# A change to a kernel

A Trainium2 kernel in raw Bass. Each change is traced through the code before it is run; then its result is given, and at the end why.

## The inputs

The reference program's inputs, by name, type and shape:

~~~text
L0_attn_x: float32 [1, 2048, 512]
L0_attn_w_qkv: float32 [512, 1536]
L0_attn_w_out: float32 [512, 512]
L0_attn_q_gain: float32 [16]
L0_ffn_gate_w: float32 [512, 8]
L0_ffn_w_gate: float32 [8, 512, 352]
L0_ffn_w_up: float32 [8, 512, 352]
L0_ffn_w_down: float32 [8, 352, 512]
L0_ffn_sw_gate: float32 [512, 704]
L0_ffn_sw_up: float32 [512, 704]
L0_ffn_sw_down: float32 [704, 512]
~~~

## The kernel

This version passes the check below. Parts that the changes do not touch are left out, as marked.

~~~python
from contextlib import ExitStack
import numpy as np
import concourse.bass as bass
import concourse.mybir as mybir
F32 = mybir.dt.float32
F32R = mybir.dt.float32r
BF16 = mybir.dt.bfloat16
I32 = mybir.dt.int32
U32 = mybir.dt.uint32
ALU = mybir.AluOpType
ACT = mybir.ActivationFunctionType
AX = mybir.AxisListType.X
P = 128
T, D = 2048, 512
NT, KC = T // P, D // P
HEADS, HD = 16, 32
HG = 4
NG = HEADS // HG
CH = 512
NC, TPC = T // CH, CH // P
E, TOPK, FH, FS = 8, 2, 352, 704
MAX_TILES = TOPK * T // P + E - 1
# ... lines 23 to 44 left out
ADDING = [i for i in range(NC) if any(n not in DIRECT for n in range(STEP_AT[i], STEP_AT[i + 1]))]
# ... lines 46 to 49 left out
def work_at(table, slot, g):
    if table is TURN_AT and isinstance(g, int) and g == 0 and slot == 0:
        for which in range(2):
            yield 0, 1, which
    for (c, part), at in table.items():
# ... lines 55 to 60 left out
def build(nc, x, w_qkv, w_out, q_gain, gate_w, w_gate, w_up, w_down, sw_gate, sw_up, sw_down,
          rope_cos, rope_sin, numbers, out):
    with ExitStack() as ctx:
        def sem(name):
            return ctx.enter_context(nc.semaphore(name))
        BASE = -(-nc.sbuf_base // 32) * 32
        TOP = 229344
        def at(name, offset, shape, dt):
            size = int(np.prod(shape[1:])) * (2 if dt == BF16 else 4)
            assert BASE + offset + size <= TOP, (name, offset, size)
            return nc.alloc_sbuf_tensor_at(name, shape, dt, offset=BASE + offset)
# ... lines 72 to 79 left out
        x_in = at("x_in", 135168, [P, 4, D], F32)
# ... lines 81 to 107 left out
        bank = [ctx.enter_context(nc.psum_tensor(f"bank{n}", [P, CH], F32)) for n in range(4)]
        y_ps, sums_ps, qkv_ps, turn_ps = bank
# ... lines 110 to 131 left out
        x1 = at("x1", 65536, [P, NT, D], F32)
        x_res = at("x_res", 193536, [P, 4, D], F32)
        rows = at("rows", 106496, [P, 4, D], F32)
        y_raw = at("y_raw", 114688, [P, 4, NG, P], F32)
        wo_l = at("wo_l", 122880, [P, NG, D], F32R)
        gw_raw = at("gw_raw", 131072, [P, KC, E], F32)
        gw_split = at("gw_split", 131200, [P, KC, 2 * E], F32R)
        wo_raw = at("wo_raw", 176128, [P, NG, D], F32)
        wo_h = at("wo_h", 185344, [P, NG, D], F32R)
# ... lines 141 to 143 left out
        x_first = [at(f"x_first{n}", 16384 + 8192 * (n // 2) + 4096 + 2048 * (n % 2), [P, D], F32) for n in range(TPC)]
        GATE, UP, DOWN = 0, 2 * KC * FH, 4 * KC * FH
        SLOT = 4 * KC * FH + 6 * D
# ... lines 147 to 151 left out
        stage = at("stage", 201728, [P, 2, D], F32)
        R0 = 179200
        logits = at("logits", R0, [P, NT, E], F32)
        shares = at("shares", R0 + 512, [P, NT, E], F32)
        top_values = at("top_values", R0 + 1024, [P, NT, E], F32)
        top_index = at("top_index", R0 + 1536, [P, NT, E], U32)
        ended = at("ended", R0, [P, MAX_TILES, E - 1], F32)
        chosen = at("chosen", R0 + 2048, [P, TOPK, NT, E], F32)
        place = at("place", R0 + 3072, [P, NT, E], F32)
        total = at("total", R0 + 3584, [P, NT, E], F32)
        before = at("before", R0 + 4096, [P, 2, NT, E], F32)
        product = at("product", R0 + 5120, [P, NT, E], F32)
        chosen_b = at("chosen_b", R0 + 5632, [P, NT, E], BF16)
        row_max = at("row_max", 205824, [P, NT], F32)
        row_sum = at("row_sum", 205888, [P, NT], F32)
        top_float = at("top_float", 205952, [P, NT, TOPK], F32)
        place_float = at("place_float", 206080, [P, TOPK, NT], F32)
        tiles_int = at("tiles_int", 206208, [P, E], I32)
        tiles_of = at("tiles_of", 206240, [P, E], F32)
        tile_end = at("tile_end", 206272, [P, 2, E], F32)
        tile_start = at("tile_start", 206336, [P, E], F32)
        tile_expert = at("tile_expert", 206368, [P, MAX_TILES], F32)
        weight = at("weight", 206528, [P, TOPK, NT], F32)
        x_tile = at("x_tile", 185344, [P, 2, D], F32)
        xt_h = at("xt_h", 189440, [P, KC, P], F32R)
        xt_l = at("xt_l", 191488, [P, KC, P], F32R)
        silu_t = at("silu_t", 193536, [P, FH], F32)
        hidden = at("hidden", 194944, [P, FH], F32)
# ... lines 180 to 186 stand in the diff
        rstd = at("rstd", 207520, [P, TPC], F32)
        mean_over = at("mean_over", 207584, [P, TPC], F32)
        ln_work = at("ln_work", 207552, [P, TPC], F32)
        place_int = at("place_int", 210784, [P, TOPK, NT], I32)
        tile_slot = at("tile_slot", 210912, [P, MAX_TILES], I32)
        tile_needs = at("tile_needs", 211072, [P, MAX_TILES], I32)
        tile_numbers = at("tile_numbers", 211392, [P, MAX_TILES], F32)
        tri_b = at("tri_b", 211584, [P, P], BF16)
        ones_b = at("ones_b", 211840, [P, P], BF16)
        start_int = at("start_int", 212096, [P, E], I32)
        zeros = at("zeros", 159744, [P, D], F32)
        HC = [(0, P), (P, P), (2 * P, FH - 2 * P)]
        xs_dram = nc.dram_tensor("x_sorted", [MAX_TILES * P, D], F32, kind="Internal").ap()
# ... lines 200 to 206 stand in the diff
        projected, res_added, ln_steps, x1_ready = sem("projected"), sem("res_added"), sem("ln_steps"), sem("x1_ready")
        x1_turned, x1T_high, x1T_low = sem("x1_turned"), sem("x1T_high"), sem("x1T_low")
        logits_done, router_steps, router_exp, tables_made = sem("logits_done"), sem("router_steps"), sem("router_exp"), sem("tables_made")
        counted = sem("counted")
        ffn_loaded = [sem(f"ffn_loaded{n}") for n in range(3)]
        ffn_high, ffn_low = sem("ffn_high"), sem("ffn_low")
# ... lines 213 to 219 stand in the diff
        tile_gated, tile_upped, tile_silu, tile_hidden = sem("tile_gated"), sem("tile_upped"), sem("tile_silu"), sem("tile_hidden")
# ... lines 221 to 227 stand in the diff
        out_rows = out.rearrange("b s d -> (b s) d")
        z_ps = [scores[:, 0, 0], scores[:, 0, 1]]
        x1T_ps = [bank[0][:], bank[1][:]]
        def y_of(t):
            return y_raw[:, t % 4] if t >= TPC else y_first[t][:]
        def x_of(t):
            return x_res[:, t % 4] if t >= TPC else x_first[t][:]
        logits_ps, counts_ps = turn_ps, qkv_ps
        gate_tile, up_tile, xt_ps, ht_ps, out_tile = scores[:, 0, 0], scores[:, 0, 1], scores[:, 1, 0], scores[:, 1, 1], bank[0]
        LOTS = E + 2
# ... lines 238 to 241 left out
        def weights_of(lot):
            if 0 < lot < LOTS - 1:
                return w_gate[lot - 1], w_up[lot - 1], w_down[lot - 1]
            half = slice(0, FH) if lot == 0 else slice(FH, FS)
            return sw_gate[:, half], sw_up[:, half], sw_down[half, :]
        def areas_of(lot, piece):
            slot, first = slot_of(lot), (GATE, UP, DOWN)[piece]
            n = KC * FH if piece < 2 else 3 * D
            r, full = FH - 2 * P, 2 * D
# ... lines 251 to 262 left out
        def load_piece(sp, lot, piece):
# ... lines 264 to 270 left out
            else:
                sp.dma_start(to[:, 0:2 * D].rearrange("p (k n) -> p k n", k=2), src[0:2 * P].rearrange("(k p) n -> p k n", p=P)).then_inc(ffn_loaded[piece], 16)
                sp.dma_start(to[0:FH - 2 * P, 2 * D:3 * D], src[2 * P:FH]).then_inc(ffn_loaded[piece], 16)
        def tail_sync(sp):
# ... lines 275 to 289 left out
            def store_half(t):
                sp.wait_ge(down_read, t + 1)
                sp.dma_start(half_dram[t * P:(t + 1) * P, :], stage[:, t % 2]).then_inc(half_stored[t % 2], 16)
            for t in range(TPC):
                store_half(t)
            sp.wait_ge(router_steps, R_STEPS)
            load_piece(sp, 1, 2)
            for t in range(TPC, 2 * TPC):
# ... lines 298 to 316 stand in the diff
                else:
                    sp.wait_ge(last_ready, t + 1 - (NT - TPC // 2))
                sp.dma_start(out_rows[t * P:(t + 1) * P, :], x1[:, t]).then_inc(out_stored, 16)
            sp.wait_ge(out_stored, 16 * NT)
        def tail_tensor(pe):
            pe.wait_ge(wo_high, 2)
# ... lines 323 to 341 left out
            pe.wait_ge(router_steps, R_STEPS)
            pe.wait_ge(product_done, 3 * NC)
            pe.wait_ge(down_read, NT)
            pe.sem_inc(tile_done, 1)
            each_tile(pe, pe_tile)
            pe_shared(pe, 1)
        def each_tile(engine, step):
            for j in range(3):
                step(engine, j, (j + 1) // 2, j % 2)
            pairs = (MAX_TILES - 7) // 2
# ... lines 352 to 354 left out
            for j in range(3 + 2 * pairs, MAX_TILES + 1):
                step(engine, j, (j + 1) // 2, j % 2)
        def is_tile(j):
            return not isinstance(j, int) or j < MAX_TILES
        def has_last(j):
            return not isinstance(j, int) or j > 0
        def has_next(j):
            return not isinstance(j, int) or j + 1 < MAX_TILES
        def pe_tile(pe, j, half, odd):
            if is_tile(j):
                needs = pe.value_load(tile_needs[0:1, bass.ds(j, 1)], min_val=1, max_val=PIECES * LOTS)
                slot = pe.value_load(tile_slot[0:1, bass.ds(j, 1)], min_val=0, max_val=1)
# ... lines 367 to 382 left out
            if has_next(j):
                turn_x_tile(pe, j + 1, half, 1 - odd)
            if has_last(j) and is_tile(j):
                pe_tile_down(pe, j)
        def pe_tile_down(pe, j):
            slot_before = pe.value_load(tile_slot[0:1, bass.ds(j - 1, 1)], min_val=0, max_val=1)
            pe.wait_ge(ht_high, j)
            pe.wait_ge(ht_low, j)
            if not isinstance(j, int) or j > 1:
                pe.wait_ge(tile_copied, j - 1)
            for m, (hs, low) in enumerate(((ht_h, 0), (ht_l, 0), (ht_h, 1))):
                for k, (k0, kn) in enumerate(HC):
                    mm = nc.tensor.matmul(out_tile[:], hs[0:kn, k, :], moving(slot_before, DOWN + (low * 3 + k) * D, D, kn),
                                          start=(m == 0 and k == 0), stop=(m == 2 and k == 2))
            mm.then_inc(tile_done, 1)
# ... lines 398 to 403 left out
        def turn_x_tile(pe, i, half, odd):
            if isinstance(i, int) and i < 2:
                pe.wait_ge(xs_first_loaded[i], 16)
            else:
                pe.wait_ge(xs_loaded[odd], 16 * half)
# ... lines 409 to 415 left out
        def pe_turn_x1(pe, s):
# ... lines 417 to 419 left out
            for k in range(KC):
                mm = nc.tensor.transpose(x1T_ps[s % 2][:, k * P:(k + 1) * P], x1[:, s, k * P:(k + 1) * P], ident[:])
            mm.then_inc(x1_turned, 1)
        def pe_logits(pe, s):
            pe.wait_ge(x1T_high, s + 1)
            pe.wait_ge(x1T_low, s + 1)
            first = 2 * E * s
            for m, (xs, n) in enumerate(((x1T_h, 2 * E), (x1T_l, E))):
# ... lines 428 to 430 left out
            mm.then_inc(logits_done, 1)
        def moving(slot, first, n, rows_=P):
            return ffn_w[0:rows_, bass.ds(slot, 1), first:first + n].rearrange("p a n -> p (a n)")
        def pe_shared(pe, half):
            lot = half * (LOTS - 1)
            slot = slot_of(lot)
            if half == 0:
# ... lines 438 to 440 left out
            for c in range(NC + 1):
                for hc, (h0, hn) in enumerate(HC):
                    b = half * NC + c
                    if c < NC:
                        n = b * 3 + hc
                        if n >= 2:
                            pe.wait_ge(product_done, n - 1)
                        for which, at_ in enumerate((GATE, UP)):
                            for m, (xs, low) in enumerate(((x1T_h, 0), (x1T_l, 0), (x1T_h, 1))):
                                for k in range(KC):
                                    mm = nc.tensor.matmul(scores[0:hn, which, n % 2, :], stationary(slot, at_, low, k, h0, hn),
# ... lines 452 to 459 stand in the diff
                        if half == 0 and n < 2:
                            for s in range(NT - TPC + 2 * n, NT - TPC + 2 * n + 2):
                                pe_turn_x1(pe, s)
# ... lines 463 to 474 stand in the diff
                        pe.wait_ge(tile_copied, MAX_TILES)
                    if hc == 0 and c:
                        b -= 1
                        pe.wait_ge(hid_high, 3 * (b + 1))
                        pe.wait_ge(hid_low, 3 * (b + 1))
                        for tt in range(TPC):
                            n = 4 * b + tt
                            if n >= 2:
                                pe.wait_ge(down_read, n - 1)
                            for m, (hs, low) in enumerate(((hid_h, 0), (hid_l, 0), (hid_h, 1))):
                                for k, (k0, kn) in enumerate(HC):
                                    first = DOWN + (low * 3 + k) * D
# ... lines 487 to 492 stand in the diff
                if t >= 2:
                    act.wait_ge(projected, t - 1)
                nc.scalar.copy(y_h[:, t % 2], y_of(t)).then_inc(y_high, 1)
            act_split_y(0)
            for t in range(NT + 2):
                if t + 1 < NT:
                    act_split_y(t + 1)
                if t % 4 == 1 and 4 < t < NT:
                    act_norm(act, t // 4 - 1, lambda i: rows[:, i], x1_ready)
                if t in LOT0_HIGH_AT:
                    piece = LOT0_HIGH_AT.index(t)
# ... lines 504 to 515 left out
            act_norm(act, NC - 1, lambda i: x1[:, TPC * (NC - 1) + i], out_ready, TPC // 2)
        def act_split_x(act, i, odd):
# ... lines 518 to 523 left out
            if not isinstance(i, int) or i + 2 < MAX_TILES:
                act.dma_start(x_tile[:, odd], xs_dram[bass.ds((i + 2) * P, P), :]).then_inc(xs_loaded[odd], 16)
        def act_tile(act, j, half, odd):
# ... lines 527 to 531 left out
            if has_last(j):
                act.wait_ge(hid_turned, j)
                if not isinstance(j, int) or j > 1:
                    act.wait_ge(tile_done, j)
                nc.scalar.copy(ht_h[:, 0:2], ht_ps[:, 0:2 * P].rearrange("p (k n) -> p k n", k=2))
                nc.scalar.copy(ht_h[0:FH - 2 * P, 2], ht_ps[0:FH - 2 * P, 2 * P:3 * P]).then_inc(ht_high, 1)
            if has_next(j):
                act_split_x(act, j + 1, 1 - odd)
            if has_last(j):
                act.wait_ge(tile_done, j + 1)
                if not isinstance(j, int) or j > 2:
# ... lines 543 to 549 stand in the diff
        def act_norm(act, c, src, done, tiles=TPC):
            act.wait_ge(ln_ready, c + 1 if done is x1_ready else NC + c + 1)
            for i in range(tiles):
                nc.scalar.activation(x1[:, TPC * c + i], src(i), ACT.Identity, bias=mean_over[:, i:i + 1], scale=rstd[:, i:i + 1]).then_inc(done, 1)
        def act_x1T(act, s):
            act.wait_ge(x1_turned, s + 1)
            nc.scalar.copy(x1T_h[:, :, s * P:(s + 1) * P],
                           x1T_ps[s % 2].rearrange("p (k n) -> p k n", k=KC)).then_inc(x1T_high, 1)
        def act_shared(act, half):
            for c in range(NC):
                b = half * NC + c
                for hc, (h0, hn) in enumerate(HC):
                    n = b * 3 + hc
# ... lines 563 to 565 left out
                    if half == 1 and n == 3 * NC:
                        act.wait_ge(ht_low, MAX_TILES)
                        for i in range(2):
                            act.wait_ge(ys_stored[i], 16 * ((MAX_TILES + 1 - i) // 2))
                    nc.scalar.activation(silu[0:hn, n % 2], scores[0:hn, 0, n % 2, :], ACT.Silu).then_inc(silu_done, 1)
                    act.wait_ge(product_done, n + 1)
                    if b:
                        act.wait_ge(down_done, 4 * b)
                    nc.scalar.copy(hid_h[0:hn, hc], silu[0:hn, n % 2]).then_inc(hid_high, 1)
                    if half == 0 and n == 0:
                        act_norm(act, NC - 1, lambda i: rows[:, i], x1_ready)
# ... lines 577 to 584 stand in the diff
        def layernorm(n, c):
            for i in range(TPC):
                nc.vector.bn_aggr(moments[:, i], stats[:, i]).then_inc(ln_steps, 1)
            nc.vector.wait_ge(ln_steps, n + 4)
            nc.vector.tensor_scalar(var_eps[:], moments[:, :, 1], LN_EPS, None, ALU.add).then_inc(ln_steps, 1)
            nc.vector.wait_ge(ln_steps, n + 5)
            if c:
                nc.vector.wait_ge(x1_ready, min(TPC * c, NT))
            if c > NC:
                nc.vector.wait_ge(out_ready, TPC * (c - NC))
            dve_rsqrt(rstd[:], ln_work[:], var_eps[:], ln_steps, n + 5)
            nc.vector.scalar_tensor_tensor(mean_over[:], moments[:, :, 0], -1.0, rstd[:], ALU.mult, ALU.mult).then_inc(ln_ready, 1)
# ... lines 597 to 603 stand in the diff
            for t in range(NT + 2):
                if t < NT:
                    dve.wait_ge(projected, t + 1)
                    if t >= 4:
                        dve.wait_ge(x1_ready, t - 3)
                    if t % 4 == 0 and t:
                        dve.wait_ge(ln_ready, t // 4)
                    nc.vector.tensor_tensor(rows[:, t % 4], z_ps[t % 2], x_of(t), ALU.add).then_inc(res_added, 1)
                    dve.wait_ge(res_added, t + 1)
                    nc.vector.bn_stats(stats[:, t % TPC], rows[:, t % 4]).then_inc(ln_steps, 1)
                if t >= TURN_LAG:
                    dve_x1T(dve, t - TURN_LAG)
                if t < NT and t % TPC == TPC - 1:
                    c = t // TPC
                    dve.wait_ge(ln_steps, LN_STEPS * c + 4)
                    layernorm(LN_STEPS * c + 4, c)
                if t in LOT0_LOW_AT:
                    piece = LOT0_LOW_AT.index(t)
                    dve.wait_ge(lot0_high, piece + 1)
                    for src, (high, low) in areas_of(0, piece):
                        last = nc.vector.tensor_tensor(low, src, high.bitcast(F32), ALU.subtract)
                    last.then_inc(lot0_low, 1)
            dve_shared(dve, 0)
# ... lines 627 to 632 stand in the diff
                t = NT - TPC + i
                nc.vector.tensor_scalar(x1[:, t], x1[:, t], moments[:, i, 0:1], rstd[:, i:i + 1],
                                        ALU.subtract, ALU.mult).then_inc(last_ready, 1)
        def dve_split_x(dve, i):
            dve.wait_ge(xt_high, i + 1)
            nc.vector.tensor_tensor(xt_l[:], xt_ps.rearrange("p (k n) -> p k n", k=KC), xt_h[:].bitcast(F32),
                                    ALU.subtract).then_inc(xt_low, 1)
        def dve_tile(dve, j, half, odd):
# ... lines 641 to 654 left out
        def final_norm(dve, c):
            n = LN_STEPS * (NC + c) + 4
            dve.wait_ge(ln_steps, n)
            layernorm(n, NC + c)
# ... lines 659 to 663 left out
        def dve_shared(dve, half):
            for c in range(NC):
                b = half * NC + c
                for hc, (h0, hn) in enumerate(HC):
                    n = b * 3 + hc
# ... lines 669 to 671 left out
                    dve.wait_ge(product_done, n + 1)
                    dve.wait_ge(hid_high, n + 1)
                    nc.vector.tensor_tensor(hid_l[0:hn, hc], silu[0:hn, n % 2], hid_h[0:hn, hc].bitcast(F32), ALU.subtract).then_inc(hid_low, 1)
                    if half == 0 and n < 2:
                        for s in range(NT - TPC + 2 * n, NT - TPC + 2 * n + 2):
                            dve_x1T(dve, s)
# ... lines 678 to 709 stand in the diff
        def done(inst):
            inst.then_inc(router_steps, 1)
            step[0] += 1
            nc.vector.wait_ge(router_steps, step[0])
        def router(dve, part):
            ve = nc.vector
            wide = [P, NT, E]
            if part == 0:
                dve.wait_ge(logits_done, NT)
                both = logits_ps[:, 0:NT * 2 * E].rearrange("p (t n) -> p t n", n=2 * E)
                done(ve.tensor_copy(logits[:], both[:, :, 0:E]))
                done(ve.tensor_tensor(logits[:], logits[:], both[:, :, E:2 * E], ALU.add))
# ... lines 722 to 726 left out
            elif part == 1:
# ... lines 728 to 730 left out
                done(ve.tensor_copy(top_float[:], top_index[:, :, 0:TOPK]))
                dve.wait_ge(numbers_loaded, 16)
                for k in range(TOPK):
                    done(ve.tensor_tensor(chosen[:, k], tile_numbers[:, 0:E].unsqueeze(1).broadcast_to(wide),
                                          top_float[:, :, k:k + 1].broadcast_to(wide), ALU.is_equal))
                done(ve.tensor_tensor(chosen_b[:], chosen[:, 0], chosen[:, 1], ALU.add))
                assert step[0] == CHOSEN_STEPS
            elif part == 2:
                dve.wait_ge(counted, 1)
                done(ve.tensor_copy(total[:], counts_ps[:, NT * E:2 * NT * E].rearrange("p (t e) -> p t e", e=E)))
                src = total[:]
                for n, far in enumerate((1, 2, 4, 8)):
                    to = before[:, n % 2]
                    done(ve.tensor_copy(to[:, 0:far], src[:, 0:far]))
                    done(ve.tensor_tensor(to[:, far:NT], src[:, far:NT], src[:, 0:NT - far], ALU.add))
                    src = to
                done(ve.tensor_tensor(before[:, 0], before[:, 1], total[:], ALU.subtract))
                done(ve.tensor_scalar(tiles_of[:], before[:, 1, NT - 1], 1.0, P - 1.0, ALU.max, ALU.add))
# ... lines 749 to 752 left out
                for n, far in enumerate((1, 2, 4)):
                    to = tile_end[:, n % 2]
                    done(ve.tensor_copy(to[:, 0:far], src[:, 0:far]))
                    done(ve.tensor_tensor(to[:, far:E], src[:, far:E], src[:, 0:E - far], ALU.add))
                    src = to
                done(ve.tensor_tensor(tile_start[:], src, tiles_of[:], ALU.subtract))
                done(ve.scalar_tensor_tensor(place[:], tile_start[:].unsqueeze(1).broadcast_to(wide), float(P), before[:, 0], ALU.mult, ALU.add))
                done(ve.tensor_tensor(place[:], place[:], counts_ps[:, 0:NT * E].rearrange("p (t e) -> p t e", e=E), ALU.add))
                for k in range(TOPK):
                    done(ve.tensor_tensor(product[:], chosen[:, k], place[:], ALU.mult))
                    done(ve.tensor_reduce(place_float[:, k], product[:], AX, ALU.add))
                done(ve.tensor_copy(place_int[:], place_float[:]))
                assert step[0] == PLACE_STEPS, step[0]
            else:
                dve.wait_ge(router_exp, 1)
                done(ve.tensor_reduce(row_sum[:], shares[:], AX, ALU.add))
                done(ve.reciprocal(row_sum[:], row_sum[:]))
                for k in range(TOPK):
                    done(ve.tensor_tensor(product[:], chosen[:, k], shares[:], ALU.mult))
                    done(ve.tensor_reduce(weight[:, k], product[:], AX, ALU.add))
                    done(ve.tensor_tensor(weight[:, k], weight[:, k], row_sum[:], ALU.mult))
                done(ve.tensor_scalar(tile_start[:], tile_start[:], 1.0, None, ALU.add))
                done(ve.tensor_copy(start_int[:], tile_start[:]))
                shape = [P, MAX_TILES, E - 1]
                done(ve.tensor_tensor(ended[:], tile_end[:, 0, 0:E - 1].unsqueeze(1).broadcast_to(shape),
                                      tile_numbers[:].unsqueeze(2).broadcast_to(shape), ALU.is_le))
                done(ve.tensor_reduce(tile_expert[:], ended[:], AX, ALU.add))
                done(ve.tensor_copy(tile_slot[:], tile_expert[:]))
                done(ve.tensor_scalar(tile_slot[:], tile_slot[:], 1, None, ALU.bitwise_and))
                done(ve.tensor_scalar(tile_expert[:], tile_expert[:], 1.0, float(PIECES), ALU.add, ALU.mult))
# ... lines 783 to 796 left out
        def pool_split_wo(pool):
            pool.wait_ge(wo_loaded, 32)
            for which in range(2):
                pool.wait_ge(turn_stored[which], 32 * NC * NG)
            nc.gpsimd.tensor_tensor(wo_h[:], wo_raw[:], ones[:, 0:1].unsqueeze(2).broadcast_to([P, NG, D]), ALU.mult).then_inc(wo_high, 1)
            nc.gpsimd.tensor_tensor(gw_split[:, :, 0:E], gw_raw[:], ones[:, 0:1].unsqueeze(2).broadcast_to([P, KC, E]), ALU.mult).then_inc(wo_high, 1)
            pool.wait_ge(wo_high, 2)
            nc.gpsimd.tensor_tensor(wo_l[:], wo_raw[:], wo_h[:].bitcast(F32), ALU.subtract).then_inc(wo_low, 1)
            nc.gpsimd.tensor_tensor(gw_split[:, :, E:2 * E], gw_raw[:], gw_split[:, :, 0:E].bitcast(F32), ALU.subtract).then_inc(wo_low, 1)
        def tail_gpsimd(pool):
            for t in range(NT):
                pool.wait_ge(y_high, t + 1)
                if t >= 2:
# ... lines 810 to 826 stand in the diff
            pool.wait_ge(router_steps, R_STEPS)
            pool.wait_ge(down_done, NT)
            for lot in range(2, LOTS):
                if lot >= 3:
                    pool.wait_ge(tile_done, pool.value_load(start_int[0:1, lot - 2:lot - 1], min_val=1, max_val=MAX_TILES + 1))
                for piece in range(PIECES):
                    split_piece(pool, lot, piece)
            pool.wait_ge(tile_done, MAX_TILES + 1)
            for i in range(2):
                pool.wait_ge(ys_stored[i], 16 * ((MAX_TILES + 1 - i) // 2))
            for t in range(NT):
# ... lines 838 to 847 stand in the diff
            return not isinstance(g, int) or g > 0
        def sums_before(g, i):
            return len(ADDING) * g + ADDING.index(i)
        def has_following(g):
            return not isinstance(g, int) or g + 1 < NG
        def each_group(engine, group):
# ... lines 854 to 859 left out
        def load_w(sp, g):
            for part in range(3):
                col = part * D + g * P
# ... lines 863 to 865 left out
        def _(sp):
            for t in range(NT):
# ... lines 868 to 870 left out
                if t == 3:
                    load_w(sp, 0)
                    sp.dma_start(tile_numbers[:], numbers.rearrange("(a h) -> a h", a=1).broadcast_to([P, MAX_TILES])).then_inc(numbers_loaded, 16)
# ... lines 874 to 877 left out
            sp.wait_ge(zero_made, 1)
            sp.dma_start(xs_dram.rearrange("(j p) d -> p j d", p=P), zeros[:].unsqueeze(1).broadcast_to([P, MAX_TILES, D])).then_inc(zero_filled, 16)
            def stack(g, c, which):
                C = NC * g + c
                n = 2 * C + which
                stacked, to = ((q_stacked, q_stack[:, c % 2]), (k_stacked, k_stack[:, :, c * CH:(c + 1) * CH]))[which]
                parts = ((0, 0, 1), (0, 1, 0))[which]
                sp.wait_ge(turn_high, n + 1)
                sp.dma_start(turn_dram[c, which, 0], turned_h[:, which].bitcast(F32)).then_inc(turn_stored[which], 16)
                sp.wait_ge(turn_low, n + 1)
                sp.dma_start(turn_dram[c, which, 1], turned_l[:, which].bitcast(F32)).then_inc(turn_stored[which], 16)
                if C:
                    sp.wait_ge(stacked, 48 * C)
                if which and g:
                    sp.wait_ge(scores_ready, 2 * (SLOTS * (g - 1) + STEP_AT[3] + TPC * (c + 1)))
                if not which and (g or c >= 2):
                    there = g if c >= 2 else g - 1
                    sp.wait_ge(scores_ready, 2 * (SLOTS * there + STEP_AT[(c - 2) % 4 + 1]))
                sp.wait_ge(turn_stored[which], 32 * (C + 1))
                for s, part in enumerate(parts):
                    sp.dma_start(to[s * HD:(s + 1) * HD].bitcast(F32),
                                 turn_dram[c, which, part].rearrange("(h d) n -> d h n", d=HD)).then_inc(stacked, 16)
# ... lines 900 to 903 left out
            def group(g):
                for slot in range(SLOTS):
                    for gg, c, which in work_at(TURN_AT, slot, g):
                        stack(gg, c, which)
                    if slot in STEP_AT and slot:
                        store_y(g, STEP_AT.index(slot) - 1)
# ... lines 910 to 920 left out
            for which in range(2):
                stack(0, 0, which)
# ... lines 923 to 925 left out
        def pe_project(g, c, tt):
            n = 4 * (NC * g + c) + tt
            if tt == 0 and c == 0:
                nc.tensor.wait_ge(w_high, g + 1)
            if later(g) or c or tt:
                nc.tensor.wait_ge(qkv_copied, n)
            tok = slice((TPC * c + tt) * P, (TPC * c + tt + 1) * P)
            for m, (xs, ws) in enumerate(((xT_h, wqkv_h), (xT_l, wqkv_h), (xT_h, wqkv_l))):
                if tt == 0 and c == 0 and m == 2:
# ... lines 935 to 939 left out
        def pe_turn(g, c, which):
            C = NC * g + c
            if which == 0:
# ... lines 943 to 945 left out
            if later(g) or c or which:
                nc.tensor.wait_ge(turn_low, 2 * C + which)
            for tt in range(TPC):
                mm = nc.tensor.transpose(turn_ps[:, tt * P:(tt + 1) * P],
                                         qk[c % 2][:, which, tt].rearrange("p h d -> p (h d)"), ident[:])
# ... lines 951 to 1000 left out
        def _(pe):
# ... lines 1002 to 1017 left out
            for which in range(2):
                pe_turn(0, 0, which)
            for tt in range(TPC):
                pe_project(0, 1, tt)
# ... lines 1022 to 1033 left out
        def act_copy_qkv(g, c, tt):
            C = NC * g + c
            n = 4 * C + tt
            nc.scalar.wait_ge(qkv_done, n + 1)
            if tt == 0 and (later(g) or c >= 2):
                nc.scalar.wait_ge(turned, 2 * (C - 1))
            if tt == 0 and c == 0:
# ... lines 1041 to 1043 left out
            nc.scalar.copy(qk[c % 2][:, :, tt], rows)
            if tt == 0 and (later(g) or c):
                nc.scalar.wait_ge(q_roped, 2 * C)
                nc.scalar.wait_ge(k_roped, 2 * C)
            nc.scalar.activation(squares[:, :, tt], rows, ACT.Square)
            if later(g):
                nc.scalar.wait_ge(pv_done, SLOTS * (g - 1) + STEP_AT[3] + 4 * c + tt + 1)
            nc.scalar.copy(v_sb[:, TPC * c + tt, :], qkv_ps[:, 2 * P:3 * P]).then_inc(qkv_copied, 1)
        def act_turn_high(g, c, which):
            C = NC * g + c
            nc.scalar.wait_ge(turned, 2 * C + which + 1)
            if later(g) or c:
                nc.scalar.wait_ge(turn_stored[which], 32 * C)
            nc.scalar.copy(turned_h[:, which], turn_ps[:]).then_inc(turn_high, 1)
# ... lines 1058 to 1063 left out
        def act_exp(g, slot):
# ... lines 1065 to 1067 left out
            if not later(g) and slot == 3:
                nc.scalar.wait_ge(zero_filled, 16)
# ... lines 1070 to 1082 left out
        def _(act):
# ... lines 1084 to 1089 left out
            for which in range(2):
                act_turn_high(0, 0, which)
            for tt in range(TPC):
                act_copy_qkv(0, 1, tt)
            def group(g):
# ... lines 1095 to 1098 left out
                nc.scalar.copy(shift_now[:], shift[:, bass.ds(2 * g, 2)]).then_inc(shift_copied, 1)
                act.wait_ge(shift_copied, g + 1)
                for slot in range(SLOTS):
                    act_exp(g, slot)
                    if slot in STEP_AT and (slot or later(g)):
                        i = STEP_AT.index(slot)
# ... lines 1105 to 1117 left out
        def dve_rsqrt(out, work, arg, ready, steps):
            n = steps
            for do in range(2):
                if do == 0:
                    nc.vector.tensor_scalar(out.bitcast(I32), arg.bitcast(I32), 1, None, ALU.arith_shift_right).then_inc(ready, 1)
                else:
                    nc.vector.tensor_scalar(out.bitcast(I32), out.bitcast(I32), -1.0, RSQRT_GUESS, ALU.mult, ALU.add).then_inc(ready, 1)
                n += 1
                nc.vector.wait_ge(ready, n)
            for _ in range(3):
                nc.vector.scalar_tensor_tensor(work, out, -0.5, out, ALU.mult, ALU.mult).then_inc(ready, 1)
                nc.vector.wait_ge(ready, n + 1)
                nc.vector.tensor_tensor(work, work, arg, ALU.mult).then_inc(ready, 1)
                nc.vector.wait_ge(ready, n + 2)
                nc.vector.scalar_tensor_tensor(out, work, 1.5, out, ALU.add, ALU.mult).then_inc(ready, 1)
                nc.vector.wait_ge(ready, n + 3)
                n += 3
        def dve_norms(g, c):
            C = NC * g + c
            nc.vector.wait_ge(qkv_copied, 4 * (C + 1))
            nc.vector.tensor_reduce(sq_sum[:], squares[:], AX, ALU.add).then_inc(norm_steps, 1)
            nc.vector.wait_ge(norm_steps, 13 * C + 1)
            nc.vector.tensor_scalar(sq_sum[:], sq_sum[:], UNIT_EPS, None, ALU.add).then_inc(norm_steps, 1)
# ... lines 1141 to 1144 left out
            nc.vector.tensor_tensor(inv_norm[:, 0], inv_norm[:, 0],
                                    gain[:, bass.ds(HG * g, HG)].unsqueeze(1).broadcast_to([P, TPC, HG]),
# ... lines 1147 to 1152 left out
        def rotate(engine, which, C, c, products, done):
            half, shape = HD // 2, [P, TPC, HG // 2, HD // 2]
            even, prod = qk[c % 2][:, which, :, 0::2, :], rope_prod[:, which]
            first, second = even[:, :, :, 0:half], even[:, :, :, half:HD]
# ... lines 1157 to 1164 left out
            engine.tensor_tensor(second, prod[:, 2], prod[:, 3], ALU.add).then_inc(done, 1)
        def dve_turn_low(g, c, which):
            n = 2 * (NC * g + c) + which
            nc.vector.wait_ge(turn_high, n + 1)
            nc.vector.tensor_tensor(turned_l[:, which], turn_ps[:], turned_h[:, which].bitcast(F32),
                                    ALU.subtract).then_inc(turn_low, 1)
        def dve_add_keys(g, slot):
# ... lines 1172 to 1181 left out
            else:
                nc.vector.tensor_tensor(key_sum[:, 0:3, lo:CH], key_sum[:, 0:3, lo:CH], probs[:, slot % 4, 0:3, lo:CH],
                                        ALU.add).then_inc(sum_dve, 1)
# ... lines 1185 to 1198 left out
        def _(dve):
# ... lines 1200 to 1221 left out
            for which in range(2):
                dve_turn_low(0, 0, which)
            dve_norms(0, 1)
            def group(g):
                for slot in range(SLOTS):
                    for work in work_at(TURN_AT, slot, g):
                        dve_turn_low(*work)
                    if slot in STEP_AT and (slot or later(g)):
                        i = STEP_AT.index(slot)
# ... lines 1231 to 1233 left out
                    for gg, c, stage in work_at(NORMALISE_AT, slot, g):
                        if stage == 0:
# ... lines 1236 to 1246 left out
        def pool_add_keys(g, slot):
# ... lines 1248 to 1258 left out
            else:
                nc.gpsimd.tensor_tensor(key_sum[:, 3, lo:CH], key_sum[:, 3, lo:CH], new, ALU.add).then_inc(sum_pool, 1)
        @block.gpsimd
        def _(pool):
            nc.gpsimd.memset(zeros[:], 0.0).then_inc(zero_made, 1)
            nc.gpsimd.memset(ones_b[:], 1.0)
# ... lines 1265 to 1272 left out
            nc.gpsimd.affine_select(out=tri_b[:], in_=ones_b[:], compare_op=ALU.is_gt, fill=0.0, base=0,
                                    pattern=[[1, P]], channel_multiplier=-1).then_inc(tables_made, 1)
# ... lines 1275 to 1280 left out
            def group(g):
                for slot in range(SLOTS):
                    if slot not in DIRECT:
                        pool_add_keys(g, slot)
                    for gg, c, stage in work_at(NORMALISE_AT, slot, g):
                        if stage == 1:
# ... lines 1287 to 1293 left out
def kernel(L0_attn_x, L0_attn_w_qkv, L0_attn_w_out, L0_attn_q_gain, L0_ffn_gate_w, L0_ffn_w_gate, L0_ffn_w_up,
# ... lines 1295 to 1297 left out
    half = HD // 2
    inv_freq = np.float32(10000.0) ** (-np.arange(half, dtype=np.float32) / np.float32(half))
    theta = np.arange(T, dtype=np.float32)[:, None] * inv_freq.astype(np.float32)[None, :]
    arrays = dict(x=L0_attn_x, w_qkv=L0_attn_w_qkv, w_out=L0_attn_w_out, q_gain=L0_attn_q_gain,
                  gate_w=L0_ffn_gate_w, w_gate=L0_ffn_w_gate, w_up=L0_ffn_w_up, w_down=L0_ffn_w_down,
                  sw_gate=L0_ffn_sw_gate, sw_up=L0_ffn_sw_up, sw_down=L0_ffn_sw_down,
                  rope_cos=np.cos(theta), rope_sin=np.sin(theta), numbers=np.arange(MAX_TILES, dtype=np.float32))
# ... lines 1305 to 1312 left out
~~~

## The check

Each version is built for the chip and then run in the instruction-level simulator with its race detector on. The run must end, and the outputs must be finite and agree with the reference within bounds. A version can fail by a data race, a semaphore race, a deadlock, NaN or inf, wrong values, a read of memory that it has not written, or a refusal by the build. The simulator fills memory that was never written with NaN and refuses most reads of bytes that still belong to an earlier tile.

## Change 1, to the kernel above

~~~diff
--- before.py
+++ after.py
@@ -180,7 +180,7 @@
         ht_h = at("ht_h", 196352, [P, 3, P], F32R)
         ht_l = at("ht_l", 197888, [P, 3, P], F32R)
         y_tile = at("y_tile", 199424, [P, 2, D], F32)
-        extra = at("extra", 133120, [P, 4, 3, D], F32)
+        extra = at("extra", 133120, [P, 4, TOPK, D], F32)
         stats = at("stats", 207360, [P, TPC, 6], F32)
         moments = at("moments", 207456, [P, TPC, 2], F32)
         var_eps = at("var_eps", 207488, [P, TPC], F32)
@@ -200,7 +200,6 @@
         ys_dram = nc.dram_tensor("y_sorted", [MAX_TILES * P, D], F32, kind="Internal").ap()
         half_dram = nc.dram_tensor("first_half", [T, D], F32, kind="Internal").ap()
         lot0_high, lot0_low, ln_ready = sem("lot0_high"), sem("lot0_low"), sem("ln_ready")
-        half_added = sem("half_added")
         wo_loaded, wo_high, wo_low = sem("wo_loaded"), sem("wo_high"), sem("wo_low")
         y_loaded = [sem(f"y_loaded{n}") for n in range(4)]
         y_high, y_low = sem("y_high"), sem("y_low")
@@ -213,7 +212,8 @@
         gated, silu_done, product_done = sem("gated"), sem("silu_done"), sem("product_done")
         hid_high, hid_low, down_done, down_read = sem("hid_high"), sem("hid_low"), sem("down_done"), sem("down_read")
         half_stored = [sem(f"half_stored{n}") for n in range(2)]
-        zero_made, zero_filled, scattered = sem("zero_made"), sem("zero_filled"), sem("scattered")
+        zero_made, zero_filled = sem("zero_made"), sem("zero_filled")
+        scattered = [sem(f"scattered{c}") for c in range(NC)]
         xs_first_loaded = [sem(f"xs_first_loaded{n}") for n in range(2)]
         xs_loaded = [sem(f"xs_loaded{n}") for n in range(2)]
         xs_turned, xt_high, xt_low = sem("xs_turned"), sem("xt_high"), sem("xt_low")
@@ -221,7 +221,7 @@
         hid_turned, ht_high, ht_low = sem("hid_turned"), sem("ht_high"), sem("ht_low")
         tile_done, tile_copied = sem("tile_done"), sem("tile_copied")
         ys_stored = [sem(f"ys_stored{n}") for n in range(2)]
-        half_loaded, gathered = [sem(f"half_loaded{n}") for n in range(4)], [sem(f"gathered{n}") for n in range(4)]
+        half_loaded, gathered = sem("half_loaded"), [sem(f"gathered{n}") for n in range(4)]
         extras_added = sem("extras_added")
         numbers_loaded = sem("numbers_loaded")
         out_ready, last_ready, out_stored = sem("out_ready"), sem("last_ready"), sem("out_stored")
@@ -298,19 +298,16 @@
                 store_half(t)
             for piece in range(2):
                 load_piece(sp, 2, piece)
-            for t in range(2 * TPC, NT):
-                store_half(t)
             load_piece(sp, 2, 2)
+            for n in range(2):
+                sp.wait_ge(half_stored[n], 16 * STASHED // 2)
+            for c in range(STASHED // TPC):
+                sp.wait_ge(scattered[c], 16 * TOPK * TPC)
+                for t in range(TPC * c, TPC * (c + 1)):
+                    sp.dma_start(x1[:, t], half_dram[t * P:(t + 1) * P, :]).then_inc(half_loaded, 16)
             for lot in range(3, LOTS):
                 for piece in range(PIECES):
                     load_piece(sp, lot, piece)
-            for n in range(2):
-                sp.wait_ge(half_stored[n], 16 * NT // 2)
-            sp.wait_ge(tile_done, MAX_TILES + 1)
-            for t in range(NT):
-                if t >= 4:
-                    sp.wait_ge(half_added, t - 3)
-                sp.dma_start(extra[:, t % 4, 0], half_dram[t * P:(t + 1) * P, :]).then_inc(half_loaded[t % 4], 16)
             for t in range(NT):
                 if t < NT - TPC // 2:
                     sp.wait_ge(out_ready, t + 1)
@@ -452,8 +449,8 @@
                                                           xs[:, k, c * CH:(c + 1) * CH],
                                                           start=(m == 0 and k == 0), stop=(m == 2 and k == KC - 1))
                             mm.then_inc(gated, 1)
-                        if half == 1 and c == 0 and hc == 0:
-                            pe_tile_down(pe, MAX_TILES)
+                            if half == 1 and c == 0 and hc == 0 and which == 0:
+                                pe_tile_down(pe, MAX_TILES)
                         if half == 0 and n == 0:
                             for s in range(NT - TURN_LAG, NT - TPC):
                                 pe_logits(pe, s)
@@ -463,12 +460,6 @@
                         if half == 0 and 1 <= n < 3:
                             for s in range(NT - TPC + 2 * n - 2, NT - TPC + 2 * n):
                                 pe_logits(pe, s)
-                        if half == 0 and n == COUNT_AT:
-                            pe.wait_ge(router_steps, CHOSEN_STEPS)
-                            pe.wait_ge(tables_made, 1)
-                            flat = chosen_b[:].rearrange("p t e -> p (t e)")
-                            nc.tensor.matmul(counts_ps[:, 0:NT * E], tri_b[:], flat, start=True, stop=True)
-                            nc.tensor.matmul(counts_ps[:, NT * E:2 * NT * E], ones_b[:], flat, start=True, stop=True).then_inc(counted, 1)
                     if half == 0 and c == NC and hc == 0:
                         turn_x_tile(pe, 0, 0, 0)
                     if half == 1 and hc == 0 and c == 1:
@@ -487,6 +478,14 @@
                                     mm = nc.tensor.matmul(bank[n % 2][:], hs[0:kn, k, tt * P:(tt + 1) * P], ffn_w[0:kn, slot, first:first + D],
                                                           start=(m == 0 and k == 0), stop=(m == 2 and k == 2))
                             mm.then_inc(down_done, 1)
+                            if half == 0 and n == COUNT_AFTER:
+                                pe_count(pe)
+        def pe_count(pe):
+            pe.wait_ge(router_steps, CHOSEN_STEPS)
+            pe.wait_ge(tables_made, 1)
+            flat = chosen_b[:].rearrange("p t e -> p (t e)")
+            nc.tensor.matmul(counts_ps[:, 0:NT * E], tri_b[:], flat, start=True, stop=True)
+            nc.tensor.matmul(counts_ps[:, NT * E:2 * NT * E], ones_b[:], flat, start=True, stop=True).then_inc(counted, 1)
         def tail_scalar(act):
             def act_split_y(t):
                 act.wait_ge(y_loaded[t % 4], 32 * (t // 4 + 1))
@@ -543,7 +542,7 @@
                     act.wait_ge(ys_stored[1 - odd], 16 * half - 16)
                 elif j == 1:
                     for n in range(2):
-                        act.wait_ge(half_stored[n], 16 * NT // 2)
+                        act.wait_ge(half_stored[n], 16 * STASHED // 2)
                 nc.scalar.copy(y_tile[:, 1 - odd], out_tile[:]).then_inc(tile_copied, 1)
                 act.wait_ge(tile_copied, j)
                 act.dma_start(ys_dram[bass.ds((j - 1) * P, P), :], y_tile[:, 1 - odd]).then_inc(ys_stored[1 - odd], 16)
@@ -577,8 +576,9 @@
                     if half == 0 and n < 2:
                         for s in range(NT - TPC + 2 * n, NT - TPC + 2 * n + 2):
                             act_x1T(act, s)
-                    if half == 1 and hc == 2 and c:
-                        act_norm(act, c - 1, lambda i: x1[:, TPC * (c - 1) + i], out_ready)
+                    if half == 1 and 3 * c + hc in APPLY_AT:
+                        ready = APPLY_AT.index(3 * c + hc)
+                        act_norm(act, ready, lambda i: x1[:, TPC * ready + i], out_ready)
                     if half == 0 and n == ROUTER_AT[0]:
                         act.wait_ge(router_steps, 4)
                         nc.scalar.activation(shares[:], shares[:], ACT.Exp).then_inc(router_exp, 1)
@@ -597,7 +597,12 @@
         LN_STEPS = 4 + 4 + 1 + 11
         CHOSEN_STEPS = 10
         TURN_LAG = 6
-        EXTRAS_AT = [(), (0, 1), (2, 3), (), (4, 5), (6, 7, 8), (), (9, 10, 11), (12, 13, 14), (), (15,), ()]
+        STASHED = 2 * TPC
+        EXTRAS_AT = [(), (), (), (3,), (4, 5), (), (9, 10), (), (11, 12, 13), (), (), ()]
+        EXTRAS_AFTER = [(0, 1, 2), (6, 7, 8), (14, 15), ()]
+        STATS_AT = [5, 7, 9]
+        NORM_AT = [5, 7, 10]
+        APPLY_AT = [6, 8, 11]
         LOT0_HIGH_AT = [9, 11, 13]
         LOT0_LOW_AT = [9, 11, 13]
         def tail_vector(dve):
@@ -627,6 +632,7 @@
             dve_split_x(dve, 0)
             each_tile(dve, dve_tile)
             dve_shared(dve, 1)
+            dve_stats(dve, NC - 1)
             final_norm(dve, NC - 1)
             dve.wait_ge(ln_ready, 2 * NC)
             for i in range(TPC // 2, TPC):
@@ -678,32 +684,43 @@
                     for part, at_ in enumerate(ROUTER_AT):
                         if half == 0 and n == at_:
                             router(dve, part)
-                    if half == 1 and hc == 0 and c:
-                        final_norm(dve, c - 1)
                     if half == 1:
                         for t in EXTRAS_AT[3 * c + hc]:
                             add_extras(dve, t)
+                        if 3 * c + hc in STATS_AT:
+                            dve_stats(dve, STATS_AT.index(3 * c + hc))
+                        if 3 * c + hc in NORM_AT:
+                            final_norm(dve, NORM_AT.index(3 * c + hc))
                 for tt in range(TPC):
                     n = 4 * b + tt
+                    t = n % NT
                     dve.wait_ge(down_done, n + 1)
-                    if half == 0:
+                    if half == 0 and t < STASHED:
                         if n >= 2:
                             dve.wait_ge(half_stored[n % 2], 16 * (n // 2))
-                        nc.vector.tensor_copy(stage[:, n % 2], bank[n % 2][:]).then_inc(down_read, 1)
+                        nc.vector.tensor_tensor(stage[:, n % 2], bank[n % 2][:], x1[:, t], ALU.add).then_inc(down_read, 1)
                     else:
-                        t = n - NT
+                        if half == 0 and tt == 0:
+                            dve.wait_ge(scattered[c], 16 * TOPK * TPC)
+                        if half == 1 and t == 0:
+                            dve.wait_ge(half_loaded, 16 * STASHED)
                         nc.vector.tensor_tensor(x1[:, t], bank[n % 2][:], x1[:, t], ALU.add).then_inc(down_read, 1)
-                        dve.wait_ge(down_read, n + 1)
-                        nc.vector.bn_stats(stats[:, tt], x1[:, t]).then_inc(ln_steps, 1)
+                if half == 1:
+                    for t in EXTRAS_AFTER[c]:
+                        add_extras(dve, t)
+        def dve_stats(dve, c):
+            dve.wait_ge(down_read, NT + TPC * (c + 1))
+            dve.wait_ge(extras_added, TOPK * TPC * (c + 1))
+            for tt in range(TPC):
+                nc.vector.bn_stats(stats[:, tt], x1[:, TPC * c + tt]).then_inc(ln_steps, 1)
         def add_extras(dve, t):
             dve.wait_ge(gathered[t % 4], 32 * (t // 4 + 1))
-            dve.wait_ge(half_added, t + 1)
             for k in range(TOPK):
-                nc.vector.scalar_tensor_tensor(x1[:, t], extra[:, t % 4, 1 + k], weight[:, k, t:t + 1], x1[:, t],
+                nc.vector.scalar_tensor_tensor(x1[:, t], extra[:, t % 4, k], weight[:, k, t:t + 1], x1[:, t],
                                                ALU.mult, ALU.add).then_inc(extras_added, 1)
                 dve.wait_ge(extras_added, TOPK * t + k + 1)
         ROUTER_AT = [2, 2, 3, 5]
-        COUNT_AT = 3
+        COUNT_AFTER = 1
         PLACE_STEPS = 38
         R_STEPS = 54
         step = [0]
@@ -810,17 +827,19 @@
                     pool.wait_ge(projected, t - 1)
                 nc.gpsimd.tensor_tensor(y_l[:, t % 2], y_of(t), y_h[:, t % 2].bitcast(F32), ALU.subtract).then_inc(y_low, 1)
             pool.wait_ge(x1_ready, NT)
-            pool.wait_ge(logits_done, NT)
+            pool.wait_ge(router_steps, CHOSEN_STEPS)
             for piece in range(2):
                 split_piece(pool, 1, piece)
             pool.wait_ge(router_steps, PLACE_STEPS)
             pool.wait_ge(zero_filled, 16)
-            for t in range(NT):
-                for k in range(TOPK):
-                    nc.gpsimd.indirect_dma_start(out=xs_dram, out_offset=bass.IndirectOffsetOnAxis(ap=place_int[:, k, t:t + 1], axis=0),
-                                                 in_=x1[:, t], in_offset=None).then_inc(scattered, 16)
+            for c in (2, 3, 0, 1):
+                for t in range(TPC * c, TPC * (c + 1)):
+                    for k in range(TOPK):
+                        nc.gpsimd.indirect_dma_start(out=xs_dram, out_offset=bass.IndirectOffsetOnAxis(ap=place_int[:, k, t:t + 1], axis=0),
+                                                     in_=x1[:, t], in_offset=None).then_inc(scattered[c], 16)
             split_piece(pool, 1, 2)
-            pool.wait_ge(scattered, 16 * TOPK * NT)
+            for c in range(NC):
+                pool.wait_ge(scattered[c], 16 * TOPK * TPC)
             for j in range(2):
                 pool.wait_ge(hid_low, 3 * NC - 1 + j)
                 pool.dma_start(x_tile[:, j], xs_dram[j * P:(j + 1) * P, :]).then_inc(xs_first_loaded[j], 16)
@@ -838,10 +857,8 @@
                 if t >= 4:
                     pool.wait_ge(extras_added, TOPK * (t - 3))
                 for k in range(TOPK):
-                    nc.gpsimd.indirect_dma_start(out=extra[:, t % 4, 1 + k], out_offset=None, in_=ys_dram,
+                    nc.gpsimd.indirect_dma_start(out=extra[:, t % 4, k], out_offset=None, in_=ys_dram,
                                                  in_offset=bass.IndirectOffsetOnAxis(ap=place_int[:, k, t:t + 1], axis=0)).then_inc(gathered[t % 4], 16)
-                pool.wait_ge(half_loaded[t % 4], 16 * (t // 4 + 1))
-                nc.gpsimd.tensor_tensor(x1[:, t], x1[:, t], extra[:, t % 4, 0], ALU.add).then_inc(half_added, 1)
         x_rows = x.rearrange("b s d -> (b s) d")
         block = ctx.enter_context(nc.Block())
         def later(g):
~~~

### Trace

1. The diff, in order.
   - `extra` shrinks from [P,4,3,D] to [P,4,2,D].
   - `half_added` goes; `scattered` becomes one semaphore per `c`; `half_loaded` becomes one.
   - `tail_sync`: stores `half_dram` only for t < 8 and reloads it straight into `x1[:, t]`.
   - `pe_shared`: `pe_tile_down(MAX_TILES)` moves between gate and up; counting moves after down product n = 1 as `pe_count` (bank 2).
   - ACT: `half_stored` threshold 16*STASHED//2; `APPLY_AT` replaces the old apply places.
   - DVE: new schedule lists, `dve_stats`, in-place adds into `x1`, and `add_extras` moved partly after the down products.
   - Pool: waits on `CHOSEN_STEPS`, scatters in order 2, 3, 0, 1, gathers into `extra[:, t%4, k]`, no longer adds.

2. Space and names. `extra` is 4*2*2048 = 16384 bytes, 133120 to 149504, inside its old span. Semaphores change by -1 +3 -3 = -1. Every list is defined in `build` before the engine programs run. Closed.

3. Can the moved count deadlock? PE at c = 1 issues n = 3 gate and up, then down 0 and 1, then `pe_count` waits `router_steps` 10. DVE reaches 10 in parts 0 and 1 at n = 2, before its down loop for c = 0. It needs `logits_done` 16, which PE finishes at its n = 2. DVE part 2 at n = 3 waits `counted`, which follows. ACT at n = 3 waits `down_done` 4; down 3 needs `down_read` 2, which DVE gives before n = 3. No cycle. Counts go to bank 2, down products to banks 0 and 1.

4. Stash for t < 8. DVE writes `stage[:, n % 2]` as bank plus `x1[:, t]`; n = 2 waits `half_stored[0]` 16, n = 7 waits `half_stored[1]` 48. Each semaphore totals 4*16 = 64 = 16*STASHED//2, so SP and ACT wait on the full total. SP stores t = 0..3, waits `R_STEPS` (DVE n = 5), then stores 4..7. DVE n = 6 needs store 4, which needs `R_STEPS` already passed. `load_piece` waits are left out.

5. Could the reload overwrite `x1` under a reader? SP waits `half_stored` (after DVE's read) and `scattered[c]` 16*2*4 = 128, the full total of that `c`. PE's transposes precede the down products that DVE waited on. `half_loaded` totals 8*16 = 128, and DVE waits 128 at half 1, t = 0. The wait on the total closes it, in line with the Trainium skill's DMA page on needing the whole increment.

6. In-place adds for t = 8..15, half 0. At tt = 0 DVE waits `scattered[2]` or `scattered[3]` for 128. Pool scatters 2 and 3 first, after `PLACE_STEPS` (DVE n = 3), so nothing circles. In half 1, `x1[8]` is read after `down_done`, and PE passed `pe.wait_ge(down_read, NT)` first. Ordered.

7. `pe_tile_down` between gate and up at half 1, n = 12: gate writes `scores[:,0,0]`, the tile product writes bank 0, up then writes `scores[:,1,0]`. `ht_high` comes from ACT's last tile step, which does not need `gated` of n = 12. No cycle.

8. Layer norm timing. `dve_stats(0)` at index 5 needs `extras_added` 8: t = 0..2 after c = 0, t = 3 at index 3. `dve_stats(1)` at index 7 needs 16, and t = 8 is done after c = 1. `dve_stats(2)` at index 9 needs 24, and t = 11 is at index 8. The last needs 32. ACT applies at 6, 8, 11, each after DVE's 5, 7, 10; DVE's `out_ready` 4, 8 and 12 come before 7, 10 and the end. The extras run t = 0..15 in order, matching `TOPK * t + k + 1`. Closed.

9. Does `add_extras` still read settled `x1`? The old lists put each t before its half-1 down add. Now `EXTRAS_AFTER = [(0, 1, 2), (6, 7, 8), (14, 15), ()]` puts 0, 1, 2, 6 and 7 after theirs, while `dve.wait_ge(down_read, n + 1)` left the down loop. What orders DVE's write and DVE's next read of the same row?

10. First trip, c = 0: rows 0..3 are n = 16..19. Before n = 19 DVE waits `down_done` 20. PE issued product 19 after `pe.wait_ge(down_read, n - 1)` = 18, so n = 16 and 17 are complete. `add_extras(0)` reads `x1[:, 0]`: covered. Its own waits on `extras_added` sit behind n = 18 and 19 in the FIFO, so rows 1, 2 and 3 are covered.

11. Middle trip, c = 1: rows 4..7 are n = 20..23. Before n = 23 DVE waits `down_done` 24; PE had waited `down_read` 22, which covers n = 20 and 21 only. Row 6 is n = 22, needing `down_read` 23. Next on DVE comes `add_extras(6)`: it waits `gathered[2]` 64 and then reads and writes `x1[:, 6]`. Pool's gather of t = 6 waits `extras_added` 6, from long before. The only thing between is the n = 23 add, with no completion wait. So the write of `x1[:, 6]` by n = 22 and its read are joined by no semaphore.

12. Does queue order suffice? The Trainium skill's VectorE page says the drain does not make a same-engine read-after-write safe, though one intervening op removed the staleness it measured; that is a measured remedy, not a semaphore edge. The kernel waits on its own engine's increments between dependent DVE steps, as in `dve.wait_ge(res_added, t + 1)` and `done`. A detector demanding such an edge meets this pair on every schedule.

13. Other places: row 7 is covered by the `extras_added` waits of t = 6; at c = 2 the extras 14 and 15 touch rows not just written; rows 4, 5 and 8 to 15 get extras before their down add, and those wait on `extras_added`.

14. Weighing: the deadlock, total and value checks close. The remaining fault is the unordered write and read of `x1[:, 6]` on DVE. The forecast is a data race, with doubt only over whether the intervening add counts as ordering.

Verdict before the run: it fails with a data race (chance of passing: 27 in 100).

### Result

The version failed with a data race.

~~~text
RaceCondition: Single-core race (core 0)
READ(x1_85) without proper synchronization with prior op WRITE(x1_85) which is DVE instruction #998, but this READ is only synchronized with DVE instructions through #997.
Prior Instruction I-11475 : DVE TensorTensor wait:S[down_done]>=23 out=[dt.float32@x1_85_set+3072:[[8192, 128], [1, 512]]] in=[dt.float32@bank0_set:[[512, 128], [1, 512]], dt.float32@x1_85_set+3072:[[8192, 128], [1, 512]]] op=AluOpType.add  update:S[down_read]++1
Current Instruction I-11479 : DVE TensorScalarPtr wait:S[gathered2]>=64 out=[dt.float32@x1_85_set+3072:[[8192, 128], [1, 512]]] in=[dt.float32@extra_139_set+2048:[[4096, 128], [1, 512]], dt.float32@weight_130_set+6:[[32, 128], [1, 1]], dt.float32@x1_85_set+3072:[[8192, 128], [1, 512]]] op0=AluOpType.mult reverse0=False op1=AluOpType.add reverse1=False apply_transpose=False is_tensor_scalar_addr=False is_scalar_tensor_tensor=True is_tensor_tensor_scan=False negate_second_output=False  update:S[extras_added]++1
~~~

## Trying a fix

Step 11 found this: message row +3072 is `x1[:, 6]`, written by the add of n = 22 (`down_done` 23) and read by `add_extras(6)` behind `gathered2` 64. A repair can supply the wait on `down_read`; one before the `EXTRAS_AFTER[c]` loop covers every row it touches.

~~~diff
--- before.py
+++ after.py
@@ -707,4 +707,5 @@
                         nc.vector.tensor_tensor(x1[:, t], bank[n % 2][:], x1[:, t], ALU.add).then_inc(down_read, 1)
                 if half == 1:
+                    dve.wait_ge(down_read, n + 1)
                     for t in EXTRAS_AFTER[c]:
                         add_extras(dve, t)
~~~

After the tt loop n is 4 * b + 3, so the wait asks for exactly the down adds already issued on DVE: 20, 24, 28, 32. It therefore cannot deadlock, whereas a wait of NT + t + 1 would for t = 8, whose down add comes later. No count or space changes. The remaining risk is a second race or a stalled schedule hidden in left-out lines, such as around the reloads; the printed orders close, so passing is likely. Chance of passing: 86 in 100.

The patched version passed the check.

The run confirms that the added edge removes the reported race; the patched version was not run on a chip. The patch cures the fault, though it makes `add_extras(6)` wait for the n = 23 add as well: row 6 needs `down_read` 23, not 24. Rows 8, 14 and 15 get their down add only after their loop, and the loop at c = 3 is empty, so the waits for 28 and 32 serve no row of their loop.

## Why change 1 failed

The rule that decides the case is that, for the checker, a read on VectorE after a write by the same engine needs a wait or an explicit drain between them; the message shows it for this pair, and the Trainium skill's VectorE page says that the per-op DRAIN does not make a same-engine read-after-write safe. Before the change, every row's extras came before its half-1 add and ended on their own `extras_added` wait, and the add was followed by a wait on `down_read`. Whether the intervening add would have hidden the staleness on a chip is unsettled.

The trace in hindsight. The forecast of a data race was right, and step 11 decided it. The result settles the doubt in step 14: an intervening add does not count as ordering for the checker. It also fits step 10, since row 2 met no report although its n = 18 add was equally uncovered by PE: the `extras_added` waits of rows 0 and 1 came between. The patched version passed, so no second fault was hidden behind this one under the check; steps 4 and 7 leaned in part on left-out lines, and neither affected the outcome.

To carry over. When a change reorders dependent VectorE accesses to one row or drops a self-wait between them, recount for each row which completion the next instruction has actually waited for; another engine's lagged wait, here `n - 1`, may leave the newest rows uncovered.
